# A change to a kernel

A Trainium2 kernel in raw Bass. Each change is traced through the code before it is run; then its result is given, and at the end why.

## The inputs

The reference program's inputs, by name, type and shape:

~~~text
dense_ctx: float32 [1024, 16]
ids: int32 [1024, 32]
tbl_0: float32 [1000, 16]
tbl_1: float32 [1000, 16]
tbl_2: float32 [1000, 16]
tbl_3: float32 [1250, 16]
tbl_4: float32 [12500, 16]
tbl_5: float32 [125000, 16]
tbl_6: float32 [125000, 16]
tbl_7: float32 [1250, 16]
tbl_8: float32 [1000, 16]
tbl_9: float32 [1250, 16]
tbl_10: float32 [1250, 16]
tbl_11: float32 [125000, 16]
tbl_12: float32 [1000, 16]
tbl_13: float32 [1000, 16]
tbl_14: float32 [12500, 16]
tbl_15: float32 [125000, 16]
tbl_16: float32 [12500, 16]
tbl_17: float32 [125000, 16]
tbl_18: float32 [125000, 16]
tbl_19: float32 [12500, 16]
tbl_20: float32 [1250, 16]
tbl_21: float32 [1000, 16]
tbl_22: float32 [125000, 16]
tbl_23: float32 [1000, 16]
tbl_24: float32 [1000, 16]
tbl_25: float32 [12500, 16]
tbl_26: float32 [1250, 16]
tbl_27: float32 [1000, 16]
tbl_28: float32 [12500, 16]
tbl_29: float32 [1000, 16]
tbl_30: float32 [1000, 16]
tbl_31: float32 [1000, 16]
W_top1: float32 [208, 512]
b_top1: float32 [512]
W_top2: float32 [512, 256]
b_top2: float32 [256]
W_top3: float32 [256, 1]
L0_rec_W0: float32 [32, 32, 64]
L0_rec_W1: float32 [32, 64, 64]
L0_rec_W2: float32 [32, 64, 64]
~~~

## The kernel

This version passes the check below.

~~~python
import concourse.bass as bass
from concourse import mybir
from contextlib import ExitStack
B, M, D, K = 1024, 32, 16, 64
P = 128
S = 64
N = S * D
BLK = N // 2
T = M * K // P
G = 4
GROUPS = T // G
J = 8
ROWS = 2 * M + 11
RING = 12
BUFFERS = 6
H1, H2 = 512, 256
HALVES = 2
UNITS = HALVES + (B - HALVES * S // 2) // S
LAST = UNITS - 1
COLS = B // 2
STEP = 4
RUN = P // STEP
BASE_ROW = M - 1
POOL_SLOTS = 4
EARLY = 4
AHEAD = 7
def half(u):
    return u < HALVES
def width(u):
    return N // 2 if half(u) else N
def fields(u):
    return J if half(u) else 2 * J
def z_at(u):
    return u * S // 4 if half(u) else (u - HALVES // 2) * S // 2
def samples(u):
    return width(u) // (2 * D)
def pool_tiles(layer, u):
    return () if (layer, u) in ((2, 0), (3, 0), (2, 1)) else (5, 6, 7)
def steps_of(layer, u):
    if layer == 1:
        return ((0, 1), (1, 1), (2, 1), (3, 1)) if u == 0 else ((0, 2), (2, 2))
    if not pool_tiles(layer, u):
        return tuple((t, 2) for t in range(0, T, 2))
    return (0, 2), (2, 2), (4, 1), (8, 2), (10, 2), (12, 2), (14, 2)
def order_of(layer, u):
    steps = [("step", i) for i in range(len(steps_of(layer, u)))]
    pool = [("pool", i) for i in range(len(pool_tiles(layer, u)))]
    if not pool:
        return steps
    if layer == 2:
        return steps[:2] + pool[:1] + steps[2:3] + pool[1:2] + steps[3:4] + pool[2:] + steps[4:]
    return steps[:3] + pool[:1] + steps[3:4] + pool[1:2] + steps[4:5] + pool[2:] + steps[5:]
CUT = 3
CUT_ORDER = ([("step", 0), ("step", 1), ("step", 2), ("pool", 0), ("pool", 1), ("pool", 2)],
             [("step", 3), ("step", 4), ("step", 5), ("step", 6)])
def sequence():
    def every(layer, u):
        return [(layer, u, i) for i in range(len(steps_of(layer, u)))]
    yield from every(1, 0)
    for u in range(LAST):
        yield from every(2, u)
        yield from every(1, u + 1)
        if u + 1 < LAST:
            yield from every(3, u)
    yield from every(3, LAST - 1)[:CUT]
    yield from every(2, LAST)
    yield from every(3, LAST - 1)[CUT:]
    yield from every(3, LAST)
def places():
    out, owner, at, made = {}, [0] * RING, 0, 0
    for number, (layer, u, i) in enumerate(sequence()):
        count = steps_of(layer, u)[i][1]
        if at + count > RING:
            at = 0
        out[layer, u, i] = number, at, max(owner[at:at + count]), made + count
        for k in range(count):
            made += 1
            owner[at + k] = made
        at += count
    return out
def pool_places():
    order = [(layer, u) for u in range(LAST - 1) for layer in (2, 3)]
    order += [(2, LAST - 1), (3, LAST - 1), (2, LAST), (3, LAST)]
    tiles = [(layer, u, i) for layer, u in order for i in range(len(pool_tiles(layer, u)))]
    return {tile: k for k, tile in enumerate(tiles)}
def banks():
    order = [(1, 0)]
    for u in range(LAST):
        order += [(2, u), (1, u + 1), (3, u)]
    order += [(2, LAST), (3, LAST)]
    out, had = {}, {}
    for n, stage in enumerate(order):
        bank = out[2, LAST][0] if stage == (3, LAST) else n % 2
        out[stage] = bank, had.get(bank)
        had[bank] = stage
    return out
PLACES, POOL_PLACES, BANKS = places(), pool_places(), banks()
def made(layer, u, i=-1):
    return PLACES[layer, u, i % len(steps_of(layer, u))][0] + 1
def made_group(layer, u, g):
    return max(made(layer, u, i) for i, (t, count) in enumerate(steps_of(layer, u)) if t // G == g)
def pool_units(layer, u):
    return sum(1 for v in range(u + 1) if pool_tiles(layer, v))
def used(layer, u):
    return PLACES[layer, u, len(steps_of(layer, u)) - 1][3]
def build(nc, ids0, ids, table, dense_t, w1a, w1b, wsq, w2, w3, wt1, bt1, wt2, bt2, wt3, out):
    fp32, i32 = mybir.dt.float32, mybir.dt.int32
    ALU = mybir.AluOpType
    ACT = mybir.ActivationFunctionType
    with ExitStack() as ctx:
        def sb(name, shape, dt=fp32):
            return ctx.enter_context(nc.sbuf_tensor(name, shape, dt))
        def ps(name, shape):
            return ctx.enter_context(nc.psum_tensor(name, shape, fp32))
        def sem(name):
            return ctx.enter_context(nc.semaphore(name))
        scratch_half = nc.dram_tensor("x0_scratch_half", (HALVES, ROWS, N // 2), fp32, kind="Internal").ap()
        scratch_full = nc.dram_tensor("x0_scratch", (UNITS - HALVES, ROWS, N), fp32, kind="Internal").ap()
        ids0_sb = sb("ids0_sb", [P, 2, J], i32)
        ids_sb = sb("ids_sb", [P, M - 1, J], i32)
        rows = [sb(f"rows{i}", [P, 2 * J * D]) for i in range(2)]
        xt = [sb(f"xt{i}", [P, S * D // 4]) for i in range(2)]
        spread = sb("spread", [P, BUFFERS, G * N])
        first = sb("first", [P, N])
        prod = sb("prod", [P, RING, N])
        prod_pool = sb("prod_pool", [P, POOL_SLOTS, N])
        square = sb("square", [M, N])
        x1_pool = sb("x1_pool", [P, N])
        x2_pool = sb("x2_pool", [P, N])
        relu_out = [sb(f"relu_out{i}", [P, BLK]) for i in range(3)]
        z = sb("z", [P, 3, COLS])
        w_1 = sb("w_1", [P, G, K])
        w_1b = sb("w_1b", [P, G, K])
        w_sq = sb("w_sq", [M, K])
        w_2 = sb("w_2", [P, T, K])
        w_3 = sb("w_3", [P, T, K])
        b_1 = sb("b_1", [P, H1 // P])
        b_2 = sb("b_2", [P, H2 // P])
        w_top3 = sb("w_top3", [P, H2 // P])
        warm = sb("warm", [1, 1])
        free = (GROUPS * LAST + GROUPS) % BUFFERS
        assert free + 2 <= BUFFERS
        old = [spread[:, free:free + 2, :].rearrange("p g n -> p (g n)"),
               prod[:, :, :].rearrange("p t n -> p (t n)")]
        at = [0, 0]
        def room(i, n):
            at[i] += n
            assert at[i] <= (2 * G * N, RING * N)[i]
            return old[i][:, at[i] - n:at[i]]
        w_top1 = room(0, 3 * H1).rearrange("p (l n) -> p l n", n=H1)
        w_dense = room(0, H1)
        dense = room(0, BLK)
        w_top2 = room(0, H1 // P * H2).rearrange("p (s n) -> p s n", n=H2)
        h_1 = room(1, H1 // P * 2 * BLK).rearrange("p (s g n) -> p s g n", g=2, n=BLK)
        h_2 = room(1, H2 // P * 2 * BLK).rearrange("p (s g n) -> p s g n", g=2, n=BLK)
        y = room(1, 2 * BLK)[0:1, :].rearrange("p (g n) -> p g n", n=BLK)
        acc = [ps(f"acc{i}", [P, BLK]) for i in range(2)]
        x1 = ps("x1", [P, N])
        x2 = ps("x2", [P, N])
        x0 = ps("x0", [P, N])
        ids0_in, ids_in, consts_in, tower_in = sem("ids0_in"), sem("ids_in"), sem("consts_in"), sem("tower_in")
        weights_in, small_in = sem("weights_in"), sem("small_in")
        idx_ready, w1_folded = sem("idx_ready"), sem("w1_folded")
        gathered = [sem(f"gathered{i}") for i in range(2)]
        turned = sem("turned")
        scratch_in = [sem(f"scratch_in{i}") for i in range(2)]
        first_in = sem("first_in")
        tile_in = [sem(f"tile_in{t}") for t in range(G)]
        spread_in = [sem(f"spread_in{i}") for i in range(BUFFERS)]
        x0_ready = sem("x0_ready")
        prod_ready, prod_free = sem("prod_ready"), sem("prod_free")
        pool_ready, pool_free = sem("pool_ready"), sem("pool_free")
        square_ready, square_free = sem("square_ready"), sem("square_free")
        x_ready = [sem(f"x{l + 1}_ready") for l in range(2)]
        x_pool_ready = [sem(f"x{l + 1}_pool_ready") for l in range(2)]
        relu_2_ready, relu_last_ready = sem("relu_2_ready"), sem("relu_last_ready")
        summed = [sem(f"summed{l}") for l in range(3)]
        h1_mm, h1_out, h2_mm, h2_out = sem("h1_mm"), sem("h1_out"), sem("h2_mm"), sem("h2_out")
        y_mm, y_out, stored = sem("y_mm"), sem("y_out"), sem("stored")
        def gathers_done(u):
            return 16 * sum(fields(v) for v in range(u % 2, u + 1, 2))
        def stores_done(u):
            return 32 * (u // 2 + 1)
        def tiles(u, t, n):
            q = GROUPS * u + t // G
            assert t % G + n <= G
            w = width(u)
            return spread[:, q % BUFFERS, t % G * w:(t % G + n) * w].rearrange("p (t n) -> p t n", n=w)
        def scratch(u, row, column=0):
            return scratch_half[u, row, column] if half(u) else scratch_full[u - HALVES, row, column]
        def loaded(u, t):
            if u == 0 and t < G:
                return tile_in[t], 16
            q = GROUPS * u + t // G
            return spread_in[q % BUFFERS], 16 * (q // BUFFERS + (q % BUFFERS > 0))
        def x2_of(u):
            return x0 if u == LAST else x2
        def x2_pool_of(u):
            return x1_pool if u == LAST else x2_pool
        def store(engine, u):
            n = width(u) // 4
            to = scratch(u, 0)
            to = bass.AP(tensor=to.tensor, offset=to.offset, ap=[[n, P], [M * 4 * n, 2], [1, n]])
            src = xt[u % 2][:, 0:n].rearrange("p (a n) -> p a n", a=1)
            engine.dma_start(to, src.to_broadcast([P, 2, n])).then_inc(scratch_in[u % 2], 16)
        def store_wrapped(engine, u):
            n = width(u) // 4
            to = scratch(u, 2 * M)
            to = bass.AP(tensor=to.tensor, offset=to.offset, ap=[[n, 4 * (ROWS - 2 * M)], [1, n]])
            engine.dma_start(to, xt[u % 2][0:4 * (ROWS - 2 * M), 0:n]).then_inc(scratch_in[u % 2], 16)
        def side(x, blk):
            return x.rearrange("p (c g n) -> p g c n", c=4, g=2)[:, blk, :, :]
        def parts(x):
            return x.rearrange("p (c n) -> p c n", c=4)
        def to_h1(t, g):
            return (x1, x0, x2)[t][:, g * BLK:(g + 1) * BLK] if t < 3 else acc[g][:, :]
        def to_h2(t, g):
            return (x1, x0)[g][:, t * BLK:(t + 1) * BLK]
        def to_y(g):
            return x2[0:1, g * BLK:(g + 1) * BLK]
        block = ctx.enter_context(nc.Block())
        @block.sync
        def _(sp):
            def load_first(u):
                sp.wait_ge(scratch_in[u % 2], stores_done(u))
                if u:
                    sp.wait_ge(x0_ready, u)
                n = width(u)
                src = scratch(u, BASE_ROW)
                src = bass.AP(tensor=src.tensor, offset=src.offset, ap=[[n, RUN], [4 * n, STEP], [1, n]])
                sp.dma_start(first[:, 0:n], src).then_inc(first_in, 16)
            def load(u, t, count, landed):
                src, n = scratch(u, t), width(u)
                src = bass.AP(tensor=src.tensor, offset=src.offset, ap=[[n, RUN], [8 * n, STEP], [1, count * n]])
                sp.dma_start(tiles(u, t, count).rearrange("p t n -> p (t n)"), src).then_inc(landed, 16)
            def load_group(u, g):
                sp.wait_ge(scratch_in[u % 2], stores_done(u))
                load(u, G * g, G, loaded(u, G * g)[0])
            sp.dma_start(ids0_sb[:, :, :], ids0).then_inc(ids0_in, 16)
            sp.dma_start(ids_sb[:, :, :], ids).then_inc(ids_in, 16)
            sp.wait_ge(turned, 1)
            store(sp, 0)
            load_first(0)
            for t in range(G):
                load(0, t, 1, tile_in[t])
            sp.wait_ge(tile_in[1], 16)
            load_group(0, 1)
            load_group(0, 2)
            load_first(1)
            load_group(0, 3)
            for u in range(LAST):
                if u >= 1:
                    sp.wait_ge(prod_ready, made_group(3, u - 1, 2))
                load_group(u + 1, 0)
                if u < HALVES:
                    sp.wait_ge(*loaded(u + 1, 0))
                if u >= 1:
                    sp.wait_ge(prod_ready, made_group(3, u - 1, 3))
                load_group(u + 1, 1)
                sp.wait_ge(prod_ready, made_group(3, u, 0))
                sp.wait_ge(square_ready, u + 1)
                load_group(u + 1, 2)
                if u + 2 < UNITS:
                    load_first(u + 2)
                sp.wait_ge(prod_ready, made_group(3, u, 1))
                if pool_tiles(3, u):
                    sp.wait_ge(pool_ready, POOL_PLACES[3, u, 2] + 1)
                load_group(u + 1, 3)
            sp.wait_ge(prod_ready, made(3, LAST - 1))
            for g in range(2):
                own = slice(64 * g, 64 * g + K)
                sp.dma_start(w_top1[own, :, :], wt1[0:3 * K, :].rearrange("(l k) n -> k l n", k=K)).then_inc(tower_in, 16)
                own = slice(64 * g, 64 * g + D)
                sp.dma_start(w_dense[own, :], wt1[3 * K:3 * K + D, :]).then_inc(tower_in, 16)
                sp.dma_start(dense[own, :], dense_t[g]).then_inc(tower_in, 16)
            sp.dma_start(w_top2[:, :, :], wt2.rearrange("(s p) n -> p s n", p=P)).then_inc(tower_in, 16)
            sp.wait_ge(y_out, 2)
            for g in range(2):
                sp.dma_start(out[S:B, :].rearrange("(u g b) o -> g o u b", g=2, b=S // 2)[g],
                             y[:, g, S // 2:COLS].rearrange("p (u b) -> p u b", b=S // 2)).then_inc(stored, 16)
                sp.dma_start(out[0:S, :].rearrange("(u g b) o -> g o u b", g=2, b=S // 4)[g],
                             y[:, g, 0:S // 2].rearrange("p (u b) -> p u b", b=S // 4)).then_inc(stored, 16)
            sp.wait_ge(stored, 64)
        @block.gpsimd
        def _(pool):
            def gather(u, part):
                if u >= UNITS:
                    return
                if part.start == 0 and u >= 2:
                    pool.wait_ge(turned, u - 1)
                for j in range(fields(u))[part]:
                    group = u if half(u) else HALVES + 2 * (u - HALVES) + j // J
                    index = ids_sb[:, group - 1, j % J:j % J + 1] if group else ids0_sb[:, 0, j:j + 1]
                    nc.gpsimd.indirect_dma_start(
                        rows[u % 2][:, j * D:(j + 1) * D], None, table,
                        bass.IndirectOffsetOnAxis(ap=index, axis=0)).then_inc(gathered[u % 2], 16)
            def products(u, layer):
                x = x1_pool if layer == 2 else x2_pool_of(u)
                if pool_tiles(layer, u):
                    pool.wait_ge(x_pool_ready[layer - 2], pool_units(layer, u))
                for i, t in enumerate(pool_tiles(layer, u)):
                    k = POOL_PLACES[layer, u, i]
                    pool.wait_ge(*loaded(u, t))
                    if k >= POOL_SLOTS:
                        pool.wait_ge(pool_free, k - POOL_SLOTS + 1)
                    nc.gpsimd.tensor_tensor(prod_pool[:, k % POOL_SLOTS, 0:width(u)], tiles(u, t, 1)[:, 0, :],
                                            x[:, 0:width(u)], ALU.mult).then_inc(pool_ready, 1)
            pool.wait_ge(idx_ready, 1)
            gather(0, slice(0, fields(0)))
            pool.wait_ge(idx_ready, 2)
            gather(1, slice(0, fields(1)))
            gather(2, slice(0, AHEAD))
            for u in range(LAST - 1):
                products(u, 2)
                gather(u + 2, slice(AHEAD, None))
                gather(u + 3, slice(0, EARLY))
                products(u, 3)
                gather(u + 3, slice(EARLY, AHEAD))
            products(LAST - 1, 2)
            products(LAST - 1, 3)
            products(LAST, 2)
            products(LAST, 3)
        @block.vector
        def _(dve):
            def turn(u):
                dve.wait_ge(gathered[u % 2], gathers_done(u))
                if u >= 2:
                    dve.wait_ge(scratch_in[u % 2], stores_done(u - 2))
                n = fields(u) * D
                nc.vector.transpose(xt[u % 2][:, 0:n].rearrange("p (g b e) -> p g e b", b=32, e=D // 4),
                                    rows[u % 2][:, 0:n].rearrange("p (g q e) -> p g e q", q=32, e=D // 4)).then_inc(turned, 1)
            def multiply(layer, u, i, x):
                t, count = steps_of(layer, u)[i]
                _, at, free, _ = PLACES[layer, u, i]
                if layer < 3:
                    dve.wait_ge(*loaded(u, t))
                if free:
                    dve.wait_ge(prod_free, free)
                n = width(u)
                nc.vector.tensor_tensor(
                    prod[:, at:at + count, 0:n], tiles(u, t, count),
                    x[:, 0:n].rearrange("p (a n) -> p a n", a=1).to_broadcast([P, count, n]),
                    ALU.mult).then_inc(prod_ready, 1)
            def layer_1(u):
                dve.wait_ge(x0_ready, u + 1)
                for i in range(len(steps_of(1, u))):
                    multiply(1, u, i, x0)
            dve.wait_ge(ids0_in, 16)
            nc.vector.tensor_tensor(ids0_sb[:, 0, :], ids0_sb[:, 0, :], ids0_sb[:, 1, :], ALU.add).then_inc(idx_ready, 1)
            dve.wait_ge(ids_in, 16)
            nc.vector.tensor_tensor(ids_sb[:, :, :], ids_sb[:, :, :], ids0_sb[:, 1:2, :].to_broadcast([P, M - 1, J]),
                                    ALU.add).then_inc(idx_ready, 1)
            dve.wait_ge(consts_in, 48)
            nc.vector.tensor_tensor(w_1[:, :, :], w_1[:, :, :], w_1b[:, :, :], ALU.add).then_inc(w1_folded, 1)
            turn(0)
            layer_1(0)
            turn(1)
            for u in range(LAST):
                dve.wait_ge(x_ready[0], u + 1)
                for i in range(len(steps_of(2, u))):
                    multiply(2, u, i, x1)
                layer_1(u + 1)
                if 0 < u and u + 2 < UNITS:
                    turn(u + 2)
                dve.wait_ge(x_ready[1], u + 1)
                if u + 1 < LAST:
                    for i in range(len(steps_of(3, u))):
                        if i == 4 and u == 0:
                            turn(2)
                        multiply(3, u, i, x2)
            for i in range(CUT):
                multiply(3, LAST - 1, i, x2)
            dve.wait_ge(x_ready[0], LAST + 1)
            for i in range(len(steps_of(2, LAST))):
                multiply(2, LAST, i, x1)
            for i in range(CUT, len(steps_of(3, LAST - 1))):
                multiply(3, LAST - 1, i, x2)
            dve.wait_ge(x_ready[1], LAST + 1)
            for i in range(len(steps_of(3, LAST))):
                multiply(3, LAST, i, x2_of(LAST))
            dve.wait_ge(relu_last_ready, 1)
            nc.vector.tensor_reduce(z[:, 2, z_at(LAST):COLS],
                                    relu_out[2][:, :].rearrange("p (c b e) -> p b c e", c=4, e=D // 4),
                                    axis=mybir.AxisListType.XY, op=ALU.add).then_inc(summed[2], 1)
        @block.scalar
        def _(act):
            def spread_out(u, to, src):
                n = width(u) // 2
                for blk in range(2):
                    for copy in range(2):
                        last = nc.scalar.activation(side(to[K * copy:K * copy + K, 0:2 * n], blk),
                                                    parts(src[K * blk:K * blk + K, 0:n]), ACT.Relu)
                return last
            def sum_kept(u, layer, src):
                if u:
                    act.wait_ge(summed[layer], u)
                n = width(u) // 2
                per_b = src[:, 0:n].rearrange("p (c b e) -> p b c e", c=4, e=D // 4)
                to = relu_out[layer][:, 0:n].rearrange("p (b c e) -> p b c e", c=4, e=D // 4)
                for b in range(samples(u)):
                    last = nc.scalar.activation(to[:, b, :, :], per_b[:, b, :, :], ACT.Relu,
                                                accum_out=z[:, layer, z_at(u) + b:z_at(u) + b + 1])
                last.then_inc(summed[layer], 1)
            def sum_2(u):
                act.wait_ge(relu_2_ready, u + 1)
                kept = relu_out[1][:, 0:width(u) // 2].rearrange("p (c b e) -> p b c e", c=4, e=D // 4)
                for b in range(samples(u)):
                    last = nc.scalar.activation(kept[:, b, :, :], kept[:, b, :, :], ACT.Copy,
                                                accum_out=z[:, 1, z_at(u) + b:z_at(u) + b + 1])
                last.then_inc(summed[1], 1)
            def base_tile(u):
                act.wait_ge(first_in, 16 * (u + 1))
                if u:
                    act.wait_ge(prod_ready, made(1, u - 1))
                nc.scalar.activation(x0[:, 0:width(u)], first[:, 0:width(u)], ACT.Copy).then_inc(x0_ready, 1)
            def squares(u):
                act.wait_ge(*loaded(u, 0))
                if u:
                    act.wait_ge(square_free, u)
                nc.scalar.activation(square[:, 0:width(u)], tiles(u, 0, 1)[0:M, 0, :],
                                     ACT.Square).then_inc(square_ready, 1)
            def stores(u):
                act.wait_ge(turned, u + 1)
                store(act, u)
                store_wrapped(act, u)
            def after_1(u):
                src = acc[BANKS[1, u][0]]
                act.wait_ge(square_free, u + 1)
                spread_out(u, x1, src).then_inc(x_ready[0], 1)
                if u < 2:
                    stores(u + 1)
                if pool_tiles(2, u):
                    spread_out(u, x1_pool, src).then_inc(x_pool_ready[0], 1)
                sum_kept(u, 0, src)
            def after_2(u):
                src = acc[BANKS[2, u][0]]
                act.wait_ge(prod_free, used(2, u))
                spread_out(u, x2_of(u), src).then_inc(x_ready[1], 1)
                if u == 0:
                    squares(1)
                if pool_tiles(3, u):
                    spread_out(u, x2_pool_of(u), src).then_inc(x_pool_ready[1], 1)
                if u:
                    act.wait_ge(summed[1], u)
                n = width(u) // 2
                nc.scalar.activation(relu_out[1][:, 0:n], src[:, 0:n], ACT.Relu).then_inc(relu_2_ready, 1)
                if 0 < u and u + 2 < UNITS:
                    stores(u + 2)
            def after_3(u):
                act.wait_ge(prod_free, used(3, u))
                src = acc[BANKS[3, u][0]]
                if u < LAST:
                    sum_kept(u, 2, src)
                else:
                    act.wait_ge(summed[2], LAST)
                    nc.scalar.activation(relu_out[2][:, :], src[:, :], ACT.Relu).then_inc(relu_last_ready, 1)
            act.dma_start(w_1[:, :, :], w1a).then_inc(consts_in, 16)
            act.dma_start(w_1b[:, :, :], w1b).then_inc(consts_in, 16)
            act.dma_start(w_sq[:, :], wsq).then_inc(consts_in, 16)
            act.dma_start(w_2[:, :, :], w2).then_inc(weights_in, 16)
            act.dma_start(w_3[:, :, :], w3).then_inc(weights_in, 16)
            act.dma_start(b_1[:, :], bt1.rearrange("(t p) -> p t", p=P), allow_slow_non_contiguous=True).then_inc(small_in, 16)
            act.dma_start(b_2[:, :], bt2.rearrange("(t p) -> p t", p=P), allow_slow_non_contiguous=True).then_inc(small_in, 16)
            act.dma_start(w_top3[:, :], wt3.rearrange("(t p) o -> p (t o)", p=P), allow_slow_non_contiguous=True).then_inc(small_in, 16)
            act.wait_ge(consts_in, 48)
            nc.scalar.activation(warm[:, :], w_sq[0:1, 0:1], ACT.Relu)
            act.wait_ge(turned, 1)
            store_wrapped(act, 0)
            base_tile(0)
            squares(0)
            after_1(0)
            for u in range(LAST):
                base_tile(u + 1)
                if u:
                    squares(u + 1)
                after_2(u)
                after_1(u + 1)
                sum_2(u)
                if u + 1 < LAST:
                    after_3(u)
            after_2(LAST)
            after_3(LAST - 1)
            sum_2(LAST)
            after_3(LAST)
            act.wait_ge(small_in, 48)
            for t in range(H1 // P):
                for g in range(2):
                    act.wait_ge(h1_mm, 2 * t + g + 1)
                    nc.scalar.activation(h_1[:, t, g, :], to_h1(t, g), ACT.Relu, bias=b_1[:, t:t + 1]).then_inc(h1_out, 1)
            for g in range(2):
                for t in range(H2 // P):
                    act.wait_ge(h2_mm, 2 * g + t + 1)
                    nc.scalar.activation(h_2[:, t, g, :], to_h2(t, g), ACT.Relu, bias=b_2[:, t:t + 1]).then_inc(h2_out, 1)
            for g in range(2):
                act.wait_ge(y_mm, g + 1)
                nc.scalar.activation(y[:, g, :], to_y(g), ACT.Copy).then_inc(y_out, 1)
        @block.tensor
        def _(pe):
            def contract(u, to, w, moving, start, stop):
                n = width(u) // 2
                for blk in range(2):
                    last = nc.tensor.matmul(parts(to[K * blk:K * blk + K, 0:n]), w, side(moving[:, 0:2 * n], blk),
                                            start=start, stop=stop)
                return last
            def bank_of(layer, u):
                bank, before = BANKS[layer, u]
                if before:
                    pe.wait_ge((summed[0], relu_2_ready, summed[2])[before[0] - 1], before[1] + 1)
                return acc[bank]
            def layer_1(u):
                to = bank_of(1, u)
                for i, (t, count) in enumerate(steps_of(1, u)):
                    pe.wait_ge(prod_ready, made(1, u, i))
                    at = PLACES[1, u, i][1]
                    for k in range(count):
                        contract(u, to, w_1[:, t + k, :], prod[:, at + k, :], t + k == 0, False).then_inc(prod_free, 1)
                pe.wait_ge(square_ready, u + 1)
                contract(u, to, w_sq[:, :], square[:, :], False, True).then_inc(square_free, 1)
            def layer(u, number, order, done=0):
                w = (w_2, w_3)[number - 2]
                to = acc[BANKS[number, u][0]] if done else bank_of(number, u)
                for kind, i in order:
                    if kind == "pool":
                        k = POOL_PLACES[number, u, i]
                        pe.wait_ge(pool_ready, k + 1)
                        contract(u, to, w[:, pool_tiles(number, u)[i], :], prod_pool[:, k % POOL_SLOTS, :], False,
                                 False).then_inc(pool_free, 1)
                        done += 1
                    else:
                        pe.wait_ge(prod_ready, made(number, u, i))
                        t, count = steps_of(number, u)[i]
                        at = PLACES[number, u, i][1]
                        for k in range(count):
                            done += 1
                            contract(u, to, w[:, t + k, :], prod[:, at + k, :], done == 1,
                                     done == T).then_inc(prod_free, 1)
                return done
            pe.wait_ge(consts_in, 48)
            pe.wait_ge(w1_folded, 1)
            layer_1(0)
            pe.wait_ge(weights_in, 32)
            for u in range(LAST):
                layer(u, 2, order_of(2, u))
                layer_1(u + 1)
                if u + 1 < LAST:
                    layer(u, 3, order_of(3, u))
            done = layer(LAST - 1, 3, CUT_ORDER[0])
            layer(LAST, 2, order_of(2, LAST))
            layer(LAST - 1, 3, CUT_ORDER[1], done)
            layer(LAST, 3, order_of(3, LAST))
            pe.wait_ge(tower_in, 112)
            for l in range(3):
                pe.wait_ge(summed[l], UNITS)
            for t in range(H1 // P):
                for l in range(3):
                    for g in range(2):
                        own = slice(64 * g, 64 * g + K)
                        nc.tensor.matmul(to_h1(t, g), w_top1[own, l, t * P:(t + 1) * P], z[own, l, :],
                                         start=l == 0, stop=False)
                for g in range(2):
                    own = slice(64 * g, 64 * g + D)
                    nc.tensor.matmul(to_h1(t, g), w_dense[own, t * P:(t + 1) * P], dense[own, :],
                                     start=False, stop=True).then_inc(h1_mm, 1)
            pe.wait_ge(small_in, 48)
            for g in range(2):
                pe.wait_ge(h1_out, 2 * (H1 // P - 1) + g + 1)
                for t in range(H2 // P):
                    for s in range(H1 // P):
                        last = nc.tensor.matmul(to_h2(t, g), w_top2[:, s, t * P:(t + 1) * P], h_1[:, s, g, :],
                                                start=s == 0, stop=s == H1 // P - 1)
                    last.then_inc(h2_mm, 1)
            for g in range(2):
                for s in range(H2 // P):
                    pe.wait_ge(h2_out, 2 * g + s + 1)
                    last = nc.tensor.matmul(to_y(g), w_top3[:, s:s + 1], h_2[:, s, g, :],
                                            start=s == 0, stop=s == H2 // P - 1)
                last.then_inc(y_mm, 1)
def kernel(**inputs):
    import numpy as np
    import concourse.bacc as bacc
    from concourse.bass_utils import run_bass_kernel_spmd
    nc = bacc.Bacc("TRN2", target_bir_lowering=False, num_devices=1)
    arrays = {}
    def give(name, a):
        arrays[name] = np.ascontiguousarray(a)
        return nc.dram_tensor(name, arrays[name].shape, mybir.dt.from_np(arrays[name].dtype),
                              kind="ExternalInput").ap()
    tables = [np.asarray(inputs[f"tbl_{i}"]) for i in range(M)]
    starts = np.cumsum([0] + [len(t) for t in tables[:-1]]).astype(np.int32)
    ids = np.asarray(inputs["ids"])
    turns = ids.reshape(M, S // 2, 4, J).transpose(2, 1, 0, 3).reshape(P, M, J)
    offsets = np.repeat(starts.reshape(4, 1, J), S // 2, axis=1).reshape(P, 1, J)
    dense = np.asarray(inputs["dense_ctx"]).T
    halves = dense[:, 0:S].reshape(D, HALVES, 2, S // 4).transpose(2, 0, 1, 3).reshape(2, D, S // 2)
    rest = dense[:, S:].reshape(D, -1, 2, S // 2).transpose(2, 0, 1, 3).reshape(2, D, COLS - S // 2)
    dense_t = np.concatenate([halves, rest], axis=2)
    w0, w1, w2 = (np.asarray(inputs[f"L0_rec_W{i}"]) for i in range(3))
    p = np.arange(P)
    i, r = p // STEP, p % STEP
    field = (i[:, None] + 8 * r[:, None] + np.arange(T)) % M
    other = ((i + 4 * r - 1) % M)[:, None] + np.zeros(G, np.int64)
    mine = field[:, 0:G]
    twice = (mine - other) % M == M // 2
    w1b = w0[other, mine]
    w1b[twice] = 0.0
    args = [give("ids0", np.concatenate([turns[:, 0:1], offsets], axis=1)),
            give("ids_rest", turns[:, 1:]),
            give("table", np.concatenate(tables)), give("dense_t", dense_t),
            give("w1a", w0[mine, other]), give("w1b", w1b), give("wsq", w0[field[0:M, 0], field[0:M, 0]]),
            give("w2", w1[field, (p % K)[:, None]]), give("w3", w2[field, (p % K)[:, None]]),
            give("wt1", inputs["W_top1"]), give("bt1", inputs["b_top1"]),
            give("wt2", inputs["W_top2"]), give("bt2", inputs["b_top2"]),
            give("wt3", inputs["W_top3"])]
    out = nc.dram_tensor("y_out_dram", (B, 1), mybir.dt.float32, kind="ExternalOutput").ap()
    build(nc, *args, out)
    r = run_bass_kernel_spmd(nc, [arrays], core_ids=[0])
    return r.results[0]["y_out_dram"]
~~~

## The check

Each version is built for the chip and then run in the instruction-level simulator with its race detector on. The run must end, and the outputs must be finite and agree with the reference within bounds. A version can fail by a data race, a semaphore race, a deadlock, NaN or inf, wrong values, a read of memory that it has not written, or a refusal by the build. The simulator fills memory that was never written with NaN and refuses most reads of bytes that still belong to an earlier tile. The race detector takes semaphore waits and drains, with what follows from them, as order. Queue order serves between TensorE's matmuls and transposes, except in the row-tile case below; on another engine it does not order a compute instruction's write after an earlier compute instruction's read, whatever the distance. It also counts as data races, when nothing orders them, two engines on one PSUM bank and 32-partition quadrant, reads included; two matmuls from different row tiles of one tiling mode into one bank and quadrant; and two Pool instructions in which different Q7 cores both read or both write the same 16 partitions, the cores being counted from each operand's start partition. A wait on an engine's compute instruction covers its earlier compute instructions. Most reads of SBUF or PSUM bytes last written under another tensor's name are refused, padding included.

## Change 1, to the kernel above

~~~diff
--- before.py
+++ after.py
@@ -124,14 +124,14 @@
         first = sb("first", [P, N])
         prod = sb("prod", [P, RING, N])
         prod_pool = sb("prod_pool", [P, POOL_SLOTS, N])
-        square = sb("square", [M, N])
+        square = sb("square", [P, N // 4])
         x1_pool = sb("x1_pool", [P, N])
         x2_pool = sb("x2_pool", [P, N])
         relu_out = [sb(f"relu_out{i}", [P, BLK]) for i in range(3)]
         z = sb("z", [P, 3, COLS])
         w_1 = sb("w_1", [P, G, K])
         w_1b = sb("w_1b", [P, G, K])
-        w_sq = sb("w_sq", [M, K])
+        w_sq = sb("w_sq", [P, K])
         w_2 = sb("w_2", [P, T, K])
         w_3 = sb("w_3", [P, T, K])
         b_1 = sb("b_1", [P, H1 // P])
@@ -153,7 +153,7 @@
         w_top2 = room(0, H1 // P * H2).rearrange("p (s n) -> p s n", n=H2)
         h_1 = room(1, H1 // P * 2 * BLK).rearrange("p (s g n) -> p s g n", g=2, n=BLK)
         h_2 = room(1, H2 // P * 2 * BLK).rearrange("p (s g n) -> p s g n", g=2, n=BLK)
-        y = room(1, 2 * BLK)[0:1, :].rearrange("p (g n) -> p g n", n=BLK)
+        y = room(1, BLK)
         acc = [ps(f"acc{i}", [P, BLK]) for i in range(2)]
         x1 = ps("x1", [P, N])
         x2 = ps("x2", [P, N])
@@ -173,7 +173,8 @@
         square_ready, square_free = sem("square_ready"), sem("square_free")
         x_ready = [sem(f"x{l + 1}_ready") for l in range(2)]
         x_pool_ready = [sem(f"x{l + 1}_pool_ready") for l in range(2)]
-        relu_2_ready, relu_last_ready = sem("relu_2_ready"), sem("relu_last_ready")
+        relu_2_ready = sem("relu_2_ready")
+        relu_1_last_ready, relu_last_ready = sem("relu_1_last_ready"), sem("relu_last_ready")
         summed = [sem(f"summed{l}") for l in range(3)]
         h1_mm, h1_out, h2_mm, h2_out = sem("h1_mm"), sem("h1_out"), sem("h2_mm"), sem("h2_out")
         y_mm, y_out, stored = sem("y_mm"), sem("y_out"), sem("stored")
@@ -210,6 +211,8 @@
             engine.dma_start(to, xt[u % 2][0:4 * (ROWS - 2 * M), 0:n]).then_inc(scratch_in[u % 2], 16)
         def side(x, blk):
             return x.rearrange("p (c g n) -> p g c n", c=4, g=2)[:, blk, :, :]
+        def quarter(x, q):
+            return side(x, q // 2)[M * q:M * q + M, 2 * (q % 2):2 * (q % 2) + 2, :]
         def parts(x):
             return x.rearrange("p (c n) -> p c n", c=4)
         def to_h1(t, g):
@@ -217,7 +220,7 @@
         def to_h2(t, g):
             return (x1, x0)[g][:, t * BLK:(t + 1) * BLK]
         def to_y(g):
-            return x2[0:1, g * BLK:(g + 1) * BLK]
+            return x2[M * g:M * g + 1, g * BLK:(g + 1) * BLK]
         block = ctx.enter_context(nc.Block())
         @block.sync
         def _(sp):
@@ -244,10 +247,9 @@
             for t in range(G):
                 load(0, t, 1, tile_in[t])
             sp.wait_ge(tile_in[1], 16)
-            load_group(0, 1)
-            load_group(0, 2)
+            for g in range(1, GROUPS):
+                load_group(0, g)
             load_first(1)
-            load_group(0, 3)
             for u in range(LAST):
                 if u >= 1:
                     sp.wait_ge(prod_ready, made_group(3, u - 1, 2))
@@ -260,12 +262,14 @@
                 sp.wait_ge(prod_ready, made_group(3, u, 0))
                 sp.wait_ge(square_ready, u + 1)
                 load_group(u + 1, 2)
-                if u + 2 < UNITS:
+                if 0 < u and u + 2 < UNITS:
                     load_first(u + 2)
                 sp.wait_ge(prod_ready, made_group(3, u, 1))
                 if pool_tiles(3, u):
                     sp.wait_ge(pool_ready, POOL_PLACES[3, u, 2] + 1)
                 load_group(u + 1, 3)
+                if u == 0:
+                    load_first(2)
             sp.wait_ge(prod_ready, made(3, LAST - 1))
             for g in range(2):
                 own = slice(64 * g, 64 * g + K)
@@ -274,13 +278,10 @@
                 sp.dma_start(w_dense[own, :], wt1[3 * K:3 * K + D, :]).then_inc(tower_in, 16)
                 sp.dma_start(dense[own, :], dense_t[g]).then_inc(tower_in, 16)
             sp.dma_start(w_top2[:, :, :], wt2.rearrange("(s p) n -> p s n", p=P)).then_inc(tower_in, 16)
-            sp.wait_ge(y_out, 2)
             for g in range(2):
-                sp.dma_start(out[S:B, :].rearrange("(u g b) o -> g o u b", g=2, b=S // 2)[g],
-                             y[:, g, S // 2:COLS].rearrange("p (u b) -> p u b", b=S // 2)).then_inc(stored, 16)
-                sp.dma_start(out[0:S, :].rearrange("(u g b) o -> g o u b", g=2, b=S // 4)[g],
-                             y[:, g, 0:S // 2].rearrange("p (u b) -> p u b", b=S // 4)).then_inc(stored, 16)
-            sp.wait_ge(stored, 64)
+                sp.wait_ge(y_out, g + 1)
+                sp.dma_start(out[g:g + 1, :], y[M * g:M * g + 1, :]).then_inc(stored, 16)
+            sp.wait_ge(stored, 32)
         @block.gpsimd
         def _(pool):
             def gather(u, part):
@@ -354,10 +355,11 @@
             nc.vector.tensor_tensor(w_1[:, :, :], w_1[:, :, :], w_1b[:, :, :], ALU.add).then_inc(w1_folded, 1)
             turn(0)
             layer_1(0)
-            turn(1)
             for u in range(LAST):
                 dve.wait_ge(x_ready[0], u + 1)
                 for i in range(len(steps_of(2, u))):
+                    if i == 1 and u == 0:
+                        turn(1)
                     multiply(2, u, i, x1)
                 layer_1(u + 1)
                 if 0 < u and u + 2 < UNITS:
@@ -401,13 +403,15 @@
                     last = nc.scalar.activation(to[:, b, :, :], per_b[:, b, :, :], ACT.Relu,
                                                 accum_out=z[:, layer, z_at(u) + b:z_at(u) + b + 1])
                 last.then_inc(summed[layer], 1)
+            def sum_from(u, layer):
+                kept = relu_out[layer][:, 0:width(u) // 2].rearrange("p (c b e) -> p b c e", c=4, e=D // 4)
+                for b in range(samples(u)):
+                    last = nc.scalar.activation(kept[:, b, :, :], kept[:, b, :, :], ACT.Copy,
+                                                accum_out=z[:, layer, z_at(u) + b:z_at(u) + b + 1])
+                last.then_inc(summed[layer], 1)
             def sum_2(u):
                 act.wait_ge(relu_2_ready, u + 1)
-                kept = relu_out[1][:, 0:width(u) // 2].rearrange("p (c b e) -> p b c e", c=4, e=D // 4)
-                for b in range(samples(u)):
-                    last = nc.scalar.activation(kept[:, b, :, :], kept[:, b, :, :], ACT.Copy,
-                                                accum_out=z[:, 1, z_at(u) + b:z_at(u) + b + 1])
-                last.then_inc(summed[1], 1)
+                sum_from(u, 1)
             def base_tile(u):
                 act.wait_ge(first_in, 16 * (u + 1))
                 if u:
@@ -417,8 +421,10 @@
                 act.wait_ge(*loaded(u, 0))
                 if u:
                     act.wait_ge(square_free, u)
-                nc.scalar.activation(square[:, 0:width(u)], tiles(u, 0, 1)[0:M, 0, :],
-                                     ACT.Square).then_inc(square_ready, 1)
+                for q in range(4):
+                    last = nc.scalar.activation(square[M * q:M * q + M, 0:width(u) // 4].rearrange("p (c n) -> p c n", c=2),
+                                                quarter(tiles(u, 0, 1)[:, 0, :], q), ACT.Square)
+                last.then_inc(square_ready, 1)
             def stores(u):
                 act.wait_ge(turned, u + 1)
                 store(act, u)
@@ -431,7 +437,11 @@
                     stores(u + 1)
                 if pool_tiles(2, u):
                     spread_out(u, x1_pool, src).then_inc(x_pool_ready[0], 1)
-                sum_kept(u, 0, src)
+                if u < LAST:
+                    sum_kept(u, 0, src)
+                else:
+                    act.wait_ge(summed[0], LAST)
+                    nc.scalar.activation(relu_out[0][:, :], src[:, :], ACT.Relu).then_inc(relu_1_last_ready, 1)
             def after_2(u):
                 src = acc[BANKS[2, u][0]]
                 act.wait_ge(prod_free, used(2, u))
@@ -478,6 +488,8 @@
                 sum_2(u)
                 if u + 1 < LAST:
                     after_3(u)
+            act.wait_ge(relu_1_last_ready, 1)
+            sum_from(LAST, 0)
             after_2(LAST)
             after_3(LAST - 1)
             sum_2(LAST)
@@ -493,7 +505,7 @@
                     nc.scalar.activation(h_2[:, t, g, :], to_h2(t, g), ACT.Relu, bias=b_2[:, t:t + 1]).then_inc(h2_out, 1)
             for g in range(2):
                 act.wait_ge(y_mm, g + 1)
-                nc.scalar.activation(y[:, g, :], to_y(g), ACT.Copy).then_inc(y_out, 1)
+                nc.scalar.activation(y[M * g:M * g + 1, :], to_y(g), ACT.Copy).then_inc(y_out, 1)
         @block.tensor
         def _(pe):
             def contract(u, to, w, moving, start, stop):
@@ -504,7 +516,9 @@
                 return last
             def bank_of(layer, u):
                 bank, before = BANKS[layer, u]
-                if before:
+                if before == (1, LAST):
+                    pe.wait_ge(relu_1_last_ready, 1)
+                elif before:
                     pe.wait_ge((summed[0], relu_2_ready, summed[2])[before[0] - 1], before[1] + 1)
                 return acc[bank]
             def layer_1(u):
@@ -515,7 +529,13 @@
                     for k in range(count):
                         contract(u, to, w_1[:, t + k, :], prod[:, at + k, :], t + k == 0, False).then_inc(prod_free, 1)
                 pe.wait_ge(square_ready, u + 1)
-                contract(u, to, w_sq[:, :], square[:, :], False, True).then_inc(square_free, 1)
+                for q in range(4):
+                    blk, c = q // 2, 2 * (q % 2)
+                    last = nc.tensor.matmul(parts(to[K * blk:K * blk + K, 0:width(u) // 2])[:, c:c + 2, :],
+                                            w_sq[M * q:M * q + M, :],
+                                            square[M * q:M * q + M, 0:width(u) // 4].rearrange("p (c n) -> p c n", c=2),
+                                            start=False, stop=q % 2 == 1)
+                last.then_inc(square_free, 1)
             def layer(u, number, order, done=0):
                 w = (w_2, w_3)[number - 2]
                 to = acc[BANKS[number, u][0]] if done else bank_of(number, u)
@@ -548,19 +568,31 @@
             layer(LAST, 2, order_of(2, LAST))
             layer(LAST - 1, 3, CUT_ORDER[1], done)
             layer(LAST, 3, order_of(3, LAST))
-            pe.wait_ge(tower_in, 112)
-            for l in range(3):
-                pe.wait_ge(summed[l], UNITS)
-            for t in range(H1 // P):
-                for l in range(3):
-                    for g in range(2):
-                        own = slice(64 * g, 64 * g + K)
-                        nc.tensor.matmul(to_h1(t, g), w_top1[own, l, t * P:(t + 1) * P], z[own, l, :],
-                                         start=l == 0, stop=False)
+            def sums_in(t, l):
+                for g in range(2):
+                    own = slice(64 * g, 64 * g + K)
+                    last = nc.tensor.matmul(to_h1(t, g), w_top1[own, l, t * P:(t + 1) * P], z[own, l, :],
+                                            start=l == 0, stop=l == 2)
+                    if l == 2:
+                        last.then_inc(h1_mm, 1)
+            def dense_in(t):
                 for g in range(2):
                     own = slice(64 * g, 64 * g + D)
-                    nc.tensor.matmul(to_h1(t, g), w_dense[own, t * P:(t + 1) * P], dense[own, :],
-                                     start=False, stop=True).then_inc(h1_mm, 1)
+                    nc.tensor.matmul(to_h1(t, g), w_dense[own, t * P:(t + 1) * P], dense[own, :], start=False, stop=False)
+            pe.wait_ge(tower_in, 112)
+            for t in range(H1 // P):
+                for l in range(2):
+                    pe.wait_ge(summed[l], UNITS)
+                    sums_in(t, l)
+                dense_in(t)
+                pe.wait_ge(summed[2], UNITS)
+                sums_in(t, 2)
+            def to_layer_3(g):
+                for s in range(H2 // P):
+                    pe.wait_ge(h2_out, 2 * g + s + 1)
+                    last = nc.tensor.matmul(to_y(g), w_top3[:, s:s + 1], h_2[:, s, g, :],
+                                            start=s == 0, stop=s == H2 // P - 1)
+                last.then_inc(y_mm, 1)
             pe.wait_ge(small_in, 48)
             for g in range(2):
                 pe.wait_ge(h1_out, 2 * (H1 // P - 1) + g + 1)
@@ -569,12 +601,9 @@
                         last = nc.tensor.matmul(to_h2(t, g), w_top2[:, s, t * P:(t + 1) * P], h_1[:, s, g, :],
                                                 start=s == 0, stop=s == H1 // P - 1)
                     last.then_inc(h2_mm, 1)
-            for g in range(2):
-                for s in range(H2 // P):
-                    pe.wait_ge(h2_out, 2 * g + s + 1)
-                    last = nc.tensor.matmul(to_y(g), w_top3[:, s:s + 1], h_2[:, s, g, :],
-                                            start=s == 0, stop=s == H2 // P - 1)
-                last.then_inc(y_mm, 1)
+                    if (t, g) == (0, 1):
+                        to_layer_3(0)
+            to_layer_3(1)
 def kernel(**inputs):
     import numpy as np
     import concourse.bacc as bacc
@@ -606,12 +635,15 @@
     args = [give("ids0", np.concatenate([turns[:, 0:1], offsets], axis=1)),
             give("ids_rest", turns[:, 1:]),
             give("table", np.concatenate(tables)), give("dense_t", dense_t),
-            give("w1a", w0[mine, other]), give("w1b", w1b), give("wsq", w0[field[0:M, 0], field[0:M, 0]]),
+            give("w1a", w0[mine, other]), give("w1b", w1b), give("wsq", w0[field[:, 0], field[:, 0]]),
             give("w2", w1[field, (p % K)[:, None]]), give("w3", w2[field, (p % K)[:, None]]),
             give("wt1", inputs["W_top1"]), give("bt1", inputs["b_top1"]),
             give("wt2", inputs["W_top2"]), give("bt2", inputs["b_top2"]),
             give("wt3", inputs["W_top3"])]
-    out = nc.dram_tensor("y_out_dram", (B, 1), mybir.dt.float32, kind="ExternalOutput").ap()
+    out = nc.dram_tensor("y_out_dram", (2, COLS), mybir.dt.float32, kind="ExternalOutput").ap()
     build(nc, *args, out)
     r = run_bass_kernel_spmd(nc, [arrays], core_ids=[0])
-    return r.results[0]["y_out_dram"]
+    y = np.asarray(r.results[0]["y_out_dram"])
+    halves = y[:, 0:S // 2].reshape(2, HALVES, S // 4).transpose(1, 0, 2)
+    rest = y[:, S // 2:].reshape(2, -1, S // 2).transpose(1, 0, 2)
+    return np.concatenate([halves.reshape(S, 1), rest.reshape(B - S, 1)])
~~~

### Trace

1. The diff, in order.
- `square` [32,1024] becomes [128,256]; `w_sq` [32,64] becomes [128,64].
- `y` becomes a full `room(1, BLK)` in old `prod`.
- New semaphore `relu_1_last_ready`.
- New view `quarter`; `to_y(g)` moves to partition 32g of `x2`.
- SP: `load_first(1)` follows group 3 of unit 0; `load_first(2)` follows group 3 of unit 1; two output DMAs replace four, and `stored` ends at 32.
- DVE: `turn(1)` moves inside layer 2 of unit 0.
- ACT: `sum_from` is split out; `squares` uses four activations; the last layer 1 goes through `relu_out[0]`; `y` is written at partition 32g.
- PE: `bank_of` gets a case; the squares use four row-sliced matmuls; the tower is reordered; `to_layer_3(0)` is interleaved.
- Host: `wsq` takes 128 rows, and the output is (2,512), reordered.

2. Constants: M=32, K=64, N=1024, BLK=512, UNITS = 2+(1024-64)//64 = 17, LAST=16. `square` shrinks from 4096 to 1024 bytes per partition and `w_sq` keeps 256 bytes. `y` shrinks from 4096 to 2048 bytes of `prod`. Space does not grow.

3. Square values. Does partition block q hold every field? Partition p has i=p//4, r=p%4 and field (i+8r)%32 for tile 0. For p=32..63, i=8..15 and r=0..3 give all 32 fields once; the same holds for 64..95 and 96..127. `w0[field[:, 0], field[:, 0]]` follows the same partitions. `quarter(x, q)` selects `blk` = q//2 and chunks 2(q%2), +1. For a full unit it is [32,2,128], 256 elements, and for a half unit 128; both equal `width(u) // 4`. The output slice `parts(...)[:, c:c + 2, :]` has the matching chunks. Each output chunk gets one 32-term contribution, so the arithmetic agrees. ACT starts at 0, 32, 64 and 96, and only partitions it wrote are read.

4. Square semaphores. Each unit still increments `square_ready` once, on the fourth activation, and `square_free` once, on the fourth matmul. A wait on an engine's compute instruction covers its earlier compute instructions. Unit 1 waits for `square_free` 1, and unit 16 for 16. The counts close.

5. Order among the four square matmuls. Each reads `w_sq[M * q:M * q + M, :]` and `square[M * q:M * q + M, ...]`. The Trainium skill's TensorE page takes the row tile from the operands' start partition and the column tile from the output's start:
- q=0: rows 0..31, output partitions 0..63, chunks 0,1.
- q=1: rows 32..63, output partitions 0..63, chunks 2,3.
- q=2: rows 64..95, output partitions 64..127, chunks 0,1.
- q=3: rows 96..127, output partitions 64..127, chunks 2,3.

All four have 32 contraction rows and 64 output columns, one tiling mode. `acc[0]` is [128,512] fp32, 2048 bytes per partition, exactly one bank.

Do the disjoint columns save q=0 and q=1? At u=0, q=0 writes columns 0..63 and 128-wide arithmetic gives q=1 columns 128..255 of the 256-wide half unit. That column figure needs correcting in the next step, but both are in the same bank and in quadrants 0 and 1.

6. Correction: for a half unit n=256 and each chunk is 64 wide, so q=0 writes columns 0..127 and q=1 writes 128..255. They are disjoint bytes in one bank. The Trainium skill's PSUM page says that two TensorE writes from different row tiles of one mode into one bank and quadrant raise a collision, and the check counts that pair as a race. Is there a wait between them? The loop has only the matmul call; `pe.wait_ge(square_ready, u + 1)` is before the loop and `last.then_inc(square_free, 1)` after it. Queue order does not serve across row tiles of one mode in one bank and quadrant. The pair q=0/q=1 is unordered, and q=2/q=3 is the same in quadrants 2 and 3. This holds at u=0, u=8 and u=16. The former square matmuls both used rows 0..31, so this pairing is new.

7. SP and DVE moves. ACT raises `x_ready[0]` to 1 before `stores(1)` waits for `turned` 2. DVE then runs step 0 of layer 2 and `turn(1)`, which needs `gathered[1]` at 128. Pool gathers unit 1 after `idx_ready` 2 with no dependence on that turn. `load_first(1)` waits for `scratch_in[1]` 32, and groups 1..3 of unit 0 are already issued. `load_first(2)` waits for `scratch_in[0]` 64, supplied by `stores(2)` in `after_1(1)` after `turn(2)` inside layer 3 of unit 0. That turn needs no data from group 3 of unit 1. No cycle is found. `first` remains guarded by `x0_ready`.

8. The last layer 1. `banks()` puts (1,16) at n=47, bank 1, and (2,16) at n=49, bank 1, so `before == (1, LAST)` applies to (2,16). PE waits for `relu_1_last_ready` 1, raised by ACT in `after_1(16)` with no need of layer 2. `sum_from(LAST, 0)` waits for that same relu before reading `relu_out[0]`, then takes `summed[0]` to 17. The early reuse of bank 1 is guarded.

9. Tower, first layer. For t=0 PE writes `x1` before `summed[2]` reaches 17. The last DVE reads of `x1` are layer 2 of unit 16, and PE has waited for their `prod_ready`. `x0`, read as x2 in the last layer 3, is written at t=1 only after `summed[2]` 17. In `sums_in` and `dense_in`, g selects both row start 64g and a separate bank, so different row tiles of one mode do not share a bank here. `h1_mm` still receives eight increments in (t,g) order.

10. Tower, tail. `to_layer_3(0)` runs at (t,g)=(0,1), after `h1_out` 8, so ACT has finished reading `x2`. It waits for `h2_out` 1 and 2, which need `h2_mm` 1 and 2, already queued by g=0. There is no cycle. `to_y(1)` starts at partition 32 in another bank, with 128 contraction rows and column tile 32. ACT writes y partitions 0 and 32; SP waits for `y_out` g+1 before each DMA, and `stored` reaches 32. The host reordering splits 64 samples into 2×2×16 and 960 into 15×2×32, matching `z_at`.

11. Weighing. The riskiest new accesses are the square matmuls. Their first pair, at unit 0, q=0 then q=1, puts row tiles 0 and 32 into bank `acc[0]`, quadrants 0 and 1, with no wait between them. It does not depend on the schedule and is reached before any of the tower. Nothing else traced fails: buffers, values and wait counts close. The forecast is a data race reported on the PSUM bank.

Verdict before the run: it fails with a data race (chance of passing: 5 in 100).

### Result

The version failed with a data race.

~~~text
PsumBankConflict: PSUM bank conflict (core 0): PE WRITE(acc0) and the earlier PE WRITE(acc0) both use PSUM bank 0, partitions 0-31, and nothing orders them: the earlier instruction is PE instruction #9 and engine PE is only synchronized with PE instructions through #0. PSUM collision: two Tensor Engine matmuls from different row tiles (stationary operands at SBUF partitions 0 and 32, tiling mode 32x64) write the same PSUM bank quadrant (partitions 0-63 and 0-63) without ordering. The PE array runs different row tiles of one tiling mode concurrently; on trn2 this is NRT error 1004 (PSUM_COLLISION) at 4 or more fp32 columns per matmul and silently wrong sums at 1-2 columns.
Prior Instruction I-4418 :  PE Matmult wait:S[square_ready]>=1 out=[dt.float32@acc0_set:[[512, 64], [1, 128]]] in=[dt.float32@square_set:[[256, 32], [1, 128]], dt.float32@w_sq_set:[[64, 32], [1, 64]]] start_tensor_calc=False stop_tensor_calc=False tile_size=(32, 64) tile_position=(0, 0) 
Current Instruction I-4419 :  PE Matmult out=[dt.float32@acc0_set+128:[[512, 64], [1, 128]]] in=[dt.float32@square_set+8192:[[256, 32], [1, 128]], dt.float32@w_sq_set+2048:[[64, 32], [1, 64]]] start_tensor_calc=False stop_tensor_calc=True tile_size=(32, 64) tile_position=(32, 0) 
~~~

## Trying a fix

Step 6 found this: I-4418 and I-4419 are q=0 and q=1 at u=0, row tiles 0 and 32 of mode 32x64 in `acc0`, partitions 0-63. Each pair sharing quadrants needs completion order; the q=2/q=3 pair is mended too.

~~~diff
--- before.py
+++ after.py
@@ -172,4 +172,5 @@
         pool_ready, pool_free = sem("pool_ready"), sem("pool_free")
         square_ready, square_free = sem("square_ready"), sem("square_free")
+        square_half = sem("square_half")
         x_ready = [sem(f"x{l + 1}_ready") for l in range(2)]
         x_pool_ready = [sem(f"x{l + 1}_pool_ready") for l in range(2)]
@@ -530,5 +531,7 @@
                         contract(u, to, w_1[:, t + k, :], prod[:, at + k, :], t + k == 0, False).then_inc(prod_free, 1)
                 pe.wait_ge(square_ready, u + 1)
-                for q in range(4):
+                for q in (0, 2, 1, 3):
+                    if q == 1:
+                        pe.wait_ge(square_half, 2 * (u + 1))
                     blk, c = q // 2, 2 * (q % 2)
                     last = nc.tensor.matmul(parts(to[K * blk:K * blk + K, 0:width(u) // 2])[:, c:c + 2, :],
@@ -536,4 +539,6 @@
                                             square[M * q:M * q + M, 0:width(u) // 4].rearrange("p (c n) -> p c n", c=2),
                                             start=False, stop=q % 2 == 1)
+                    if q % 2 == 0:
+                        last.then_inc(square_half, 1)
                 last.then_inc(square_free, 1)
             def layer(u, number, order, done=0):
~~~

Matmuls q=0 and q=2 write different quadrants, so they may overlap. Both finish before q=1 and q=3, which also use different quadrants. `square_half` gains two counts per unit and PE waits for exactly that total; the increments need nothing behind the wait, so no cycle arises. Buffers and arithmetic stay. The remaining risk is a later fault in the reordered tower or the final layer 1, where the traced waits close. Chance of passing: 87 in 100.

The patched version passed the check.

The run confirms that `square_half` orders q=1 and q=3 behind both q=0 and q=2, and that nothing hidden failed in the simulator; the patched version was not run on a chip. It cures the fault and keeps the four-way split and the rest of the change. It gives up overlap across the two pairs. The one wait also puts q=1 behind q=2, which the quadrants do not require. No other printed place needs the same mend.

## Why change 1 failed

The deciding rule is in the check's text, and the Trainium skill's PSUM page agrees: different row tiles of one tiling mode may not write one bank and quadrant together, and disjoint columns do not help. Before the change `contract` used rows 0 to 31 for both square matmuls, which also wrote different quadrants. A chip would be harmed: that page reports error 1004 measured at 4 or more fp32 columns.

The trace in hindsight. The forecast was right. Steps 5 and 6 decided it.

Step 5 is false in "q=0 writes columns 0..63". Chunks are 64 wide and q=0 takes two, so the range is 0..127, as step 6 corrects; the message's +128 offset and [1, 128] pattern confirm it.

The other recounted numbers hold: (1, 16) at n=47 and (2, 16) at n=49, both bank 1; `h1_mm` 8; `tower_in` 112; `scratch_in[0]` 64.

The patched version keeps the `turn(1)` move, the `load_first` moves, `relu_1_last_ready` and the tower reordering, so the doubts closed in steps 7 to 10 are settled for the simulator only. It also keeps the split squares of steps 3 and 4, whose values and counts passed there.

To carry over. When matmuls read operand slices that lie in different row tiles, list for each pair of matmuls with no wait between them the row tile, the PSUM bank and the output quadrants. Different row tiles of one mode in one bank and quadrant need an order between them, even when their columns are disjoint.
